# A change to a kernel

A Trainium2 kernel in Tile. Each change is traced through the code before it is run; then its result is given, and at the end why.

## The inputs

From the reference program:

~~~python
kernel_name = 'mk_cond_resid_d1_seqx_r2_324d77'
_drawn_inputs = setup_inputs
def setup_inputs(seed: int=0):
    np.random.seed(seed)
    _w = jnp.asarray
    def _rec_inputs():
        import jax
        import jax.numpy as jnp
        _rk = jax.random.key(seed)
        x = 7.22e-05 + 1 * jax.random.normal(jax.random.fold_in(_rk, 1), (16, 512, 1024), jnp.float32)
        _lenS = 512 - jax.random.randint(jax.random.fold_in(_rk, 7), (16,), 0, max(1, 512 // 4) + 1, jnp.int32)
        _lenS2 = 512 - jax.random.randint(jax.random.fold_in(_rk, 8), (16,), 0, max(1, 512 // 4) + 1, jnp.int32)
        cond_2048 = jax.random.bernoulli(jax.random.fold_in(_rk, 11), 0.5063, (16, 1024)).astype(jnp.float32)
        return (x, cond_2048)
    x, cond_2048 = _rec_inputs()
    def _L0_cond_setup():
        import jax, jax.numpy as jnp
        import numpy as np
        NH = 8
        NEG = -1e+30
        key = jax.random.key(seed)
        k1, k2, k3, k4 = jax.random.split(key, 4)
        B, D, T = (4, 512, 1024)
        x = jax.random.normal(k1, (B, D, T), dtype=jnp.float32)
        mask = jax.random.randint(k2, (B, T), 0, 2).astype(jnp.float32)
        lim = float(np.sqrt(6.0 / (D + D)))
        Wq = jax.random.uniform(k3, (D, D), dtype=jnp.float32, minval=-lim, maxval=lim)
        Wo = jax.random.uniform(k4, (D, D), dtype=jnp.float32, minval=-lim, maxval=lim)
        return {'x': x, 'mask': mask, 'Wq': Wq, 'Wo': Wo}
    _L0_cond_all = _L0_cond_setup()
    _L0_cond_in = {k: v for k, v in _L0_cond_all.items() if k in ('Wq', 'Wo')}
    del _L0_cond_all
    return {'x': x, 'cond_2048': cond_2048, 'L0_cond_Wq': _L0_cond_in['Wq'], 'L0_cond_Wo': _L0_cond_in['Wo']}
def setup_inputs(seed=0):
    import zlib
    import numpy as np
    out = dict(_drawn_inputs(seed))
    spreads = {}
    factors = {}
    for name, (base, spread) in spreads.items():
        noise = np.random.default_rng([zlib.crc32(name.encode()), seed]).standard_normal(out[name].shape)
        drawn = base * np.exp(spread * noise) if base else spread * noise
        out[name] = jnp.asarray(drawn.astype(out[name].dtype))
    for name, factor in factors.items():
        out[name] = (out[name] * factor).astype(out[name].dtype)
    return out
~~~

## The kernel

This version passes the check below. Parts that the changes do not touch are left out, as marked.

~~~python
from contextlib import ExitStack, contextmanager
import numpy as np
import concourse.bacc as bacc
import concourse.bass as bass
import concourse.tile as tile
from concourse import mybir
from concourse.bass_utils import run_bass_kernel_spmd
from concourse.masks import make_identity
F32 = mybir.dt.float32
F32R = mybir.dt.float32r
F16 = mybir.dt.float16
I32 = mybir.dt.int32
AF = mybir.ActivationFunctionType
ALU = mybir.AluOpType
AX = mybir.AxisListType
PS = bass.MemoryType.PSUM
P = 128
D = 512
T = 1024
H = 8
DK = 64
NP = H // 2
DC = D // P
TB = T // P
SCALE = 0.125
NEG = -1.0e30
C = 544
CT = C - 512
CH = C // 2
CQ = C + 2
CM = C
HG = H // 2
CI = T - 512 - 3 * P - CT
NB = TB + 1
NMIN = 384
MMAX = 60.0
MMIN = 2.0 ** -13
SX = 256.0
SW = 4096.0
XMAX = 32768.0
WMAX = 16384.0
HPO = 300
class Fast:
    def __init__(self, ctx, tc, x, x_nat, mask_t, wq_t, wo_t, out):
# ... lines 45 to 47 left out
        pool = lambda name, bufs, **k: ctx.enter_context(tc.tile_pool(name=name, bufs=bufs, **k))
# ... lines 49 to 54 left out
        self.st = {}
# ... lines 56 to 60 left out
    def sb(self, shape, dt, tag, bufs=1):
        return self.one.tile(shape, dt, tag=tag, bufs=bufs, name=tag)
    def pm(self, shape):
        return self.ps_m.tile(shape, F32, tag="m", name="pm")
    def setup(self, mask_t):
        nc, const = self.nc, self.const
        B = self.B
        fixed = self.fixed = lambda name, shape, dt=F32: const.tile(shape, dt, name=name)
# ... lines 69 to 71 left out
        nc.vector.memset(self.tri, 1.0)
        nc.gpsimd.affine_select(out=self.tri, in_=self.tri, pattern=[[1, P]], compare_op=ALU.is_gt, fill=0.0,
                                base=0, channel_multiplier=-1)
        self.on16 = fixed("on16", [P, P], F16)
        nc.vector.memset(self.on16, 1.0)
        def iota(name, shape, pattern, base=0, mult=0, dt=F32):
            t = fixed(name, shape, dt)
            nc.gpsimd.iota(t, pattern=pattern, base=base, channel_multiplier=mult,
                           allow_small_or_imprecise_dtypes=True)
            return t
        self.tok = iota("tok", [P, TB], [[P, TB]], 0, 1)
# ... lines 83 to 96 left out
    def setup2(self):
# ... lines 98 to 102 left out
        for t in (self.xh, self.xl):
            nc.gpsimd.memset(t[:, :, CM + 1:], 0.0)
        self.big = fixed("big", [P, self.B + 2])
        self.par = fixed("par", [P, 2])
        nc.vector.tensor_tensor(self.par, self.quad[:, 0:2], self.quad[:, 2:4], ALU.add)
# ... lines 108 to 112 left out
    def load(self, name, c, half=None, after=None):
        if name not in self.w:
            self.w[name] = tuple(self.fixed("w" + name + k, [P, DC, D], F16) for k in "hl")
        cols = slice(0, D) if half is None else slice(half * D // 2, (half + 1) * D // 2)
        raw = self.sb([P, D], F32, "xa", 13)[:, cols]
        self.once(self.nc.sync.dma_start(out=raw, in_=self.src[name][c * P:(c + 1) * P, cols]), after)
        self.raw[name, c, half] = raw, cols
    def split(self, name, c, half=None):
        nc = self.nc
        raw, cols = self.raw[name, c, half]
        hi, lo = (w[:, c, cols] for w in self.w[name])
        nc.scalar.activation(hi, raw, AF.Copy, scale=SW)
        nc.vector.scalar_tensor_tensor(lo, raw, SW, hi, ALU.mult, ALU.subtract)
    def slots(self, b0, b1):
        nc = self.nc
        B = b1 - b0
        NC = B * TB
# ... lines 130 to 135 left out
        pr = self.pm([P, B, TB])
        nc.tensor.matmul(pr, lhsT=self.tri, rhs=mh, start=True, stop=False)
        for s in range(1, TB):
            nc.tensor.matmul(pr[:, :, s:], lhsT=self.on16, rhs=mh[:, :, :TB - s], start=False, stop=(s == TB - 1))
# ... lines 140 to 166 left out
    def facts(self, b0, b1):
        nc = self.nc
        B = b1 - b0
# ... lines 170 to 186 left out
        pe = self.pm([P, B])
        nc.tensor.matmul(pe, lhsT=self.on16, rhs=eh, start=True, stop=True)
        nc.vector.tensor_scalar(t, pe, float(T), None, ALU.is_equal)
        nc.vector.tensor_tensor(ok, ok, t, ALU.mult)
# ... lines 191 to 213 left out
    def behind(self, *ins):
        with ExitStack() as st:
            for i in ins:
                st.enter_context(self.tc.issue_after(i))
            yield
    def once(self, dma, after):
        if after is not None:
            self.tc.add_manual_dep(dma.ins, after.name,
                                   mybir.DependencyInfo(mybir.DependencyClass.Sync, mybir.DependencyReason.DATA),
                                   reason="other transfers come first")
    def warm(self, n):
        t = self.ps_av.tile([P, P], F32, tag="av", name="warm")
        with self.behind(self.pe):
            for _ in range(n):
                self.nc.tensor.matmul(t, lhsT=self.on16, rhs=self.on16, start=True, stop=True)
    def rows(self, idx, tile):
        n = idx.shape[0]
        with self.behind(*self.pool):
            self.pool = [self.nc.gpsimd.indirect_dma_start(out=tile[:n], out_offset=None, in_=self.x,
                                                           in_offset=bass.IndirectOffsetOnAxis(ap=idx, axis=0)).ins]
        return tile
    def gather(self, b, j):
        s = self.st[b]
        if j < 4:
            s["xa"].append(self.rows(s["idx"][:, j:j + 1], self.sb([P, D], F32, "xa", 13)))
        else:
            s["xt"] = self.rows(s["idx"][:CT, 4:5], self.sb([P, D], F32, "xt"))
    def start(self, b):
        s = self.st[b] = {"xa": [], "xx": [], "v": [], "c": [], "nm": [], "corr": [], "rd": [], "xm": []}
        s["ms2"] = self.sb([P, 2 * DC], F32, "ms2", 2)
    def load_half(self, b, k, after=None):
        c, h = k // 2, k % 2
        t = self.sb([P, T // 2], F32, *((("xm", 2), ("ub", 3), ("xi", 4), ("xi", 4))[k // 2 if b < 2 else 0]))
        self.once(self.nc.sync.dma_start(out=t, in_=self.x_nat[b, c * P:(c + 1) * P, h * T // 2:(h + 1) * T // 2]), after)
        self.st[b]["xm"].append(t)
    def sum_half(self, b, k):
        s = self.st[b]
        with self.behind(*self.exp):
            self.nc.scalar.activation(s["xm"][k], s["xm"][k], AF.Copy, accum_out=s["ms2"][:, k:k + 1])
    def xsplit(self, dst, src, scaled=False):
        nc = self.nc
        with self.tc.high_priority(offset=HPO):
            if scaled:
                nc.vector.tensor_copy(self.xh[dst], src)
                self.xs = nc.vector.tensor_tensor(self.xl[dst], src, self.xh[dst], ALU.subtract).ins
            else:
                nc.scalar.activation(self.xh[dst], src, AF.Copy, scale=SX)
                self.xs = nc.vector.scalar_tensor_tensor(self.xl[dst], src, SX, self.xh[dst], ALU.mult, ALU.subtract).ins
    def range_x(self, b, c):
        nc, s = self.nc, self.st[b]
        if c == 0:
            s["top4"] = self.sb([P, DC], F32, "top4", 2)
        nc.vector.tensor_reduce(s["top4"][:, c:c + 1], self.xh[:, c, :CM + 1], AX.X, ALU.max, apply_absolute_value=True)
        if c == DC - 1:
            nc.vector.tensor_reduce(self.big[:, b:b + 1], s["top4"], AX.X, ALU.max)
    def range_w(self, name):
        wh = self.w[name][0]
        k = self.B + "qo".index(name)
        self.nc.vector.tensor_reduce(self.big[:, k:k + 1], wh, AX.XY, ALU.max, apply_absolute_value=True)
    def ranges(self):
        nc, B = self.nc, self.B
        ok = self.sb([P, B + 2], F16, "okr")
        nc.vector.tensor_scalar(ok[:, :B], self.big[:, :B], XMAX, None, ALU.is_le)
        nc.vector.tensor_scalar(ok[:, B:], self.big[:, B:], WMAX, None, ALU.is_le)
        pe = self.pm([P, B + 2])
        nc.tensor.matmul(pe, lhsT=self.on16, rhs=ok, start=True, stop=True)
        least = self.sb([P, 1], F32, "okl")
        nc.vector.tensor_reduce(least, pe, AX.X, ALU.min)
        nc.vector.tensor_scalar(least, least, float(P), None, ALU.is_equal)
        nc.vector.tensor_scalar(self.ok, self.ok, least, None, ALU.mult)
    def xt(self, b, k):
        nc, s = self.nc, self.st[b]
        n = P if k < 4 else CT
        x = s["xa"][k] if k < 4 else s["xt"]
        if b == 0:
            pt = self.ps_s.tile([P, 2, D], F32, tag="s", name="pss")[:, 0, :DC * n].rearrange("p (c n) -> p c n", c=DC)
        else:
            pt = self.pm([P, DC, n])
        for c in range(DC):
            self.pe = nc.tensor.transpose(pt[:, c, :], x[:n, c * P:(c + 1) * P], self.ident[:n, :n]).ins
        self.last_xt = self.pe
        self.xsplit((slice(None), slice(None), slice(k * P, k * P + n)), pt)
        self.last_xs = self.xs
        if k == 4:
            ms = self.sb([P, DC], F32, "ms", 2)
            m = s["ms2"].rearrange("p (c h) -> p c h", h=2)
            with self.behind(s["at"]):
                nc.vector.tensor_tensor(ms, m[:, :, 0], m[:, :, 1], ALU.add)
            nc.vector.tensor_scalar(ms, ms, SX / T, None, ALU.mult)
            self.xsplit((slice(None), slice(None), CM), ms, True)
    def query(self, b, e, g):
        nc, s = self.nc, self.st[b]
        if e == 0 and g == 0:
            s["q"] = self.sb([P, DC, CQ], F32, "q")
        cols = slice(0, CH) if g == 0 else slice(CH, CQ)
        pq = self.pm([P, CQ - CH])[:, :cols.stop - cols.start]
        wh, wl = self.w["q"]
        k = 0
        for c in range(DC):
            for w, xx in ((wh, self.xh), (wh, self.xl), (wl, self.xh)):
                nc.tensor.matmul(pq, lhsT=w[:, c, e * P:(e + 1) * P], rhs=xx[:, c, cols],
                                 start=(k == 0), stop=(k == 3 * DC - 1))
                k += 1
        nc.scalar.activation(s["q"][:, e, cols], pq, AF.Copy, scale=1.0 / (SX * SW))
        if g:
            q = s["q"][:, e, NMIN:C]
            nc.vector.tensor_tensor(q, q, s["hr"], ALU.mult)
    def qsplit(self, b, e):
# ... lines 322 to 333 left out
        nc.sync.dma_start(out=xx[up, 3, :], in_=hl[up, 0, :])
        s["xx"].append(xx)
    def squares(self, v, dst, act=False, first=False):
        nc = self.nc
        sq = self.sb([P, H, DK], F32, "tmp", 2)[:, :v.shape[1]]
        if act:
            i = nc.scalar.activation(sq, v, AF.Square).ins
            if first:
                self.exp = [i]
        else:
            nc.vector.tensor_tensor(sq, v, v, ALU.mult)
        nc.vector.tensor_reduce(dst, sq, AX.X, ALU.add)
    def value(self, b, e):
        nc, s = self.nc, self.st[b]
        if e == 0:
            s["sd"] = self.sb([P, DC, H], F32, "sd")
        pv = self.pm([P, 4, P])
        for k in range(4):
            nc.tensor.transpose(pv[:, k, :], s["q"][:, e, k * P:(k + 1) * P], self.ident)
        v = self.sb([P, 4, P], F32, "v", 6)
        nc.scalar.copy(v, pv)
        s["v"].append(v)
        self.squares(v.rearrange("p k (h d) -> p (k h) d", h=2), s["sd"][:, e, :], e < 2 if b == 0 else e == 0, b == 0)
    def value_tail(self, b, g):
        nc, s = self.nc, self.st[b]
        if g == 0:
            s["vt"] = []
            s["sdt"] = self.sb([P, H], F32, "sdt")
        q = self.sb([P, 2, HG, CT], F32, "qt")
        nc.scalar.copy(q, s["q"][:, 2 * g:2 * g + 2, 512:C].unsqueeze(2).broadcast_to([P, 2, HG, CT]))
        pv = self.pm([P, 2, P])
        for k in range(2):
            nc.tensor.transpose(pv[:, k, :], q[:, k].rearrange("p r t -> p (r t)"), self.ident)
        v = self.sb([P, HG, DK], F32, "tmp", 2)
        split = lambda t: t.rearrange("p (k h) d -> p k h d", h=2)
        nc.vector.tensor_tensor(split(v), pv.rearrange("p k (h d) -> p k h d", h=2),
                                self.par.unsqueeze(1).unsqueeze(3).broadcast_to([P, 2, 2, DK]), ALU.mult)
        self.squares(v, s["sdt"][:, HG * g:HG * g + HG], g == (b > 0), b == 0)
        t = self.sb([P, 2, HG, DK], F32R, "vt", 3)
        nc.scalar.copy(t[:, 0], v)
        nc.vector.tensor_tensor(t[:, 1], v, t[:, 0].bitcast(F32), ALU.subtract)
        s["vt"].append(t)
    def shift(self, b, g):
        self.top(b, g)
        self.bottom(b, g)
    def top(self, b, g):
        nc, s = self.nc, self.st[b]
        hs = slice(HG * g, HG * g + HG)
        sm = self.sb([P, HG], F32, "sm", 2)
        nc.vector.tensor_reduce(sm.rearrange("p (e h) -> p e h", h=2),
                                s["sd"][:, 2 * g:2 * g + 2, :].rearrange("p e (k h) -> p e h k", h=2), AX.X, ALU.max)
        nc.vector.tensor_tensor(sm, sm, s["sdt"][:, hs], ALU.max)
        pt = self.pm([HG, P])
        nc.tensor.transpose(pt, sm, self.ident)
        m = s["m"] = self.sb([HG, 1], F32, "m", 2)
        nc.vector.tensor_reduce(m, pt, AX.X, ALU.max)
    def bottom(self, b, g):
        nc, s = self.nc, self.st[b]
        m = s["m"]
        pb = self.pm([P, HG])
        s["at"] = nc.tensor.transpose(pb, m.broadcast_to([HG, P]), self.ident[:HG, :HG]).ins
        nm = self.sb([P, HG + 1], F32, "nm", 4)
        nc.vector.tensor_scalar(nm[:, :HG], pb, -SCALE, None, ALU.mult)
        t = self.sb([P, HG], F32, "nq", 2)
        nc.vector.tensor_tensor(t, nm[:, :HG], self.quad, ALU.mult)
        s["top"] = nc.vector.tensor_reduce(nm[:, HG:], t, AX.X, ALU.add).ins
        okm = self.sb([P, HG], F32, "okm")
        nc.vector.tensor_scalar(okm, nm[:, :HG], -MMAX, None, ALU.is_ge)
        nc.vector.scalar_tensor_tensor(okm, nm[:, :HG], -MMIN, okm, ALU.is_le, ALU.mult)
        ok1 = self.sb([P, 1], F32, "ok1")
        nc.vector.tensor_reduce(ok1, okm, AX.X, ALU.min)
        nc.vector.tensor_tensor(self.ok[:, b:b + 1], self.ok[:, b:b + 1], ok1, ALU.mult)
        corr = self.sb([P, HG + 1], F32, "corr", 6)
        nc.scalar.activation(corr, nm, AF.Exp)
        nc.vector.tensor_scalar(corr, corr, self.npad[:, b:b + 1], None, ALU.mult)
        s["nm"].append(nm)
        s["corr"].append(corr)
    def means(self, b):
        nc, s = self.nc, self.st[b]
        s["mq"] = self.sb([P, DC], F32, "mq", 3)
        nc.vector.tensor_scalar(s["mq"], s["q"][:, :, CM], SX, None, ALU.mult)
    def scores(self, b, p, i):
        nc, s = self.nc, self.st[b]
        if "z" not in s:
            s["z"] = self.sb([P, H, 4], F32, "z", 2)
            s["zt"] = self.sb([P, 2], F32, "zt", 2)
        if i is None:
            pt = self.ps_s.tile([P, 2, 512], F32, tag="s", name="pss")
            for a in range(2):
                for g in range(2):
                    for r in range(HG):
                        xx, k = s["xx"][2 * p + r // 2], r % 2
                        nc.tensor.matmul(pt[r * CT:(r + 1) * CT, g, :CH], lhsT=xx[:, 2 * k, 512:C],
                                         rhs=xx[:, 2 * k + a, g * CH:(g + 1) * CH], start=(a == 0), stop=(a == 1))
            t = self.sb([P, C], F32, "p", 9)
            nc.scalar.activation(t.rearrange("p (g c) -> p g c", g=2), pt[:, :, :CH], AF.Exp,
                                 bias=s["nm"][p][:, HG:], scale=SCALE, accum_out=s["zt"][:, p:p + 1])
            hi = self.sb([P, C], F32R, "c", 3)
            lo = t.bitcast(F32R)
            nc.vector.tensor_copy(hi, t)
            nc.vector.tensor_tensor(lo, t, hi.bitcast(F32), ALU.subtract)
            s["pt"] = self.sb([P, 2, C], F32R, "pt")
            half = slice(0, DK), slice(DK, P)
            for k in range(2):
                nc.sync.dma_start(out=s["pt"][half[k], k, :].bitcast(F32), in_=hi[half[k]].bitcast(F32))
                nc.sync.dma_start(out=s["pt"][half[1 - k], k, :].bitcast(F32), in_=lo[half[k]].bitcast(F32))
            return None
        xx, k = s["xx"][p // 2], p % 2
        pt = self.ps_s.tile([P, 2, 512], F32, tag="s", name="pss")
        for a in range(2):
            for g in range(2):
                nc.tensor.matmul(pt[:, g, :CH], lhsT=xx[:, 2 * k, i * P:(i + 1) * P],
                                 rhs=xx[:, 2 * k + a, g * CH:(g + 1) * CH], start=(a == 0), stop=(a == 1))
        t = self.sb([P, C], F32, "p", 9)
        self.exp = [nc.scalar.activation(t.rearrange("p (g c) -> p g c", g=2), pt[:, :, :CH], AF.Exp,
                                         bias=s["nm"][p // HG][:, p % HG:p % HG + 1], scale=SCALE,
                                         accum_out=s["z"][:, p, i:i + 1]).ins]
        return t
    def attend(self, b, p, i, ps):
        nc, s = self.nc, self.st[b]
        if i == 0:
            s["pav"] = self.ps_av.tile([P, 2, 512], F32, tag="av", name="pav")
        for g in range(2):
            for k in range(2):
                cols = slice(g * CH, (g + 1) * CH)
                if i < 4:
                    nc.tensor.matmul(s["pav"][k * DK:(k + 1) * DK, g, :CH], lhsT=s["v"][p][:, i, k * DK:(k + 1) * DK],
                                     rhs=ps[k][:, cols], start=(i == 0), stop=False)
                else:
                    nc.tensor.matmul(s["pav"][:, g, :CH], lhsT=s["vt"][p // 2][:, k, p % 2 * 2:p % 2 * 2 + 2, :],
                                     rhs=s["pt"][:, p % 2, cols], start=False, stop=(k == 1))
        if i == 4:
            c = self.sb([P, C], F32, "c", 3)
            nc.scalar.copy(c.rearrange("p (g c) -> p g c", g=2), s["pav"][:, :, :CH])
            s["c"].append(c)
    def recip(self, b, p):
        nc, s = self.nc, self.st[b]
        hs, g = slice(2 * p, 2 * p + 2), p // 2
        corr = s["corr"][g]
        r = self.sb([P, 9], F32, "r", 2)
        m = r[:, :8].rearrange("p (h k) -> p h k", k=4)
        k = 9 if p % 2 == 0 else 8
        nc.vector.tensor_tensor(m, s["z"][:, hs, :], corr[:, p % 2 * 2:p % 2 * 2 + 2].unsqueeze(2).broadcast_to([P, 2, 4]), ALU.subtract)
        if k == 9:
            nc.vector.tensor_tensor(r[:, 8:], s["zt"][:, g:g + 1], corr[:, HG:], ALU.subtract)
        nc.vector.tensor_scalar(r[:, :k], r[:, :k], 1e-35, 1.0 / SX, ALU.max, ALU.mult)
        nc.vector.reciprocal(r[:, :k], r[:, :k])
        nc.vector.tensor_tensor(m, m, self.hit[:, b, :].unsqueeze(1).broadcast_to([P, 2, 4]), ALU.mult)
        if k == 9:
            nc.vector.tensor_tensor(r[:, 8:], r[:, 8:], self.hit_t[:, b:b + 1], ALU.mult)
        pt = self.pm([9, P])
        nc.tensor.transpose(pt[:k], r[:, :k], self.ident)
        rr = self.sb([9, P], F32, "rr", 2)
        with self.tc.high_priority(offset=HPO):
            nc.vector.tensor_copy(rr[:k], pt[:k])
        rd = self.dram.tile([9, P], F32, tag="rd", name="rd")
        s["rd"].append(rd)
        nc.sync.dma_start(out=rd[:k], in_=rr[:k])
        rb = self.sb([P, C], F32, "rb", 2)
        for k in range(2):
            half = slice(k * DK, (k + 1) * DK)
            nc.sync.dma_start(out=rb[half, :512],
                              in_=rd[4 * k:4 * k + 4, :].rearrange("k t -> (k t)").unsqueeze(0).broadcast_to([DK, 512]))
            t = (2 * p + k) % HG * CT
            nc.sync.dma_start(out=rb[half, 512:], in_=s["rd"][2 * g][8:9, t:t + CT].broadcast_to([DK, CT]))
        s.setdefault("rb", {})[p] = rb
    def norm(self, b, p):
        nc, s = self.nc, self.st[b]
        group = self.group[b]
        k = b - group[0]
        o = k * CT
        if p == 0:
            s["ch"] = self.sb([P, NP, 512], F16, "ch") if b < self.B - 1 else self.xh[:, :, :512]
            s["cl"] = self.sb([P, NP, 512], F16, "cl") if b < self.B - 1 else self.xl[:, :, :512]
            if k == 0:
                s["ct"] = self.sb([P, NP, P], F16, "cth"), self.sb([P, NP, P], F16, "ctl")
            else:
                s["ct"] = self.st[b - 1]["ct"]
            th, tl = s["ct"]
            k += len(group) * CT
            nc.vector.tensor_copy(th[:, :, k], s["mq"])
            nc.vector.tensor_tensor(tl[:, :, k], s["mq"], th[:, :, k], ALU.subtract)
        th, tl = (t[:, p, o:o + CT] for t in s["ct"])
        c = s["c"][p]
        nc.vector.tensor_tensor(c, c, s["rb"][p], ALU.mult)
        nc.vector.scalar_tensor_tensor(c[:, NMIN:], s["nh"], s["mq"][:, p:p + 1], c[:, NMIN:], ALU.mult, ALU.add)
        ch, cl = s["ch"][:, p, :], s["cl"][:, p, :]
        nc.vector.tensor_copy(ch, c[:, :512])
        nc.vector.tensor_tensor(cl, c[:, :512], ch, ALU.subtract)
        nc.vector.tensor_copy(th, c[:, 512:])
        nc.vector.tensor_tensor(tl, c[:, 512:], th, ALU.subtract)
    def product(self, ch, cl, cols, po=None, es=range(DC)):
        nc = self.nc
        if po is None:
            po = self.pm([P, D])
        wh, wl = self.w["o"]
        for e in es:
            for k, (a, w) in enumerate(((ch, wh), (ch, wl), (cl, wh))):
                nc.tensor.matmul(po[:cols.stop - cols.start], lhsT=a[:, e, cols], rhs=w[:, e, :],
                                 start=(e == 0 and k == 0), stop=(e == DC - 1 and k == 2))
        return po
    def plus(self, x, po):
        self.nc.vector.scalar_tensor_tensor(x, po, 1.0 / (SX * SW), x, ALU.mult, ALU.add)
    def project(self, b, i, *part):
        s = self.st[b]
        po = self.product(s["ch"], s["cl"], slice(i * P, (i + 1) * P), *part)
        x = s["xa"][i]
        with self.tc.high_priority(offset=HPO):
            self.plus(x, po)
        self.scatter(s["idx"][:, i:i + 1], x)
    def late(self, b, j, tag="xi", bufs=4):
        s = self.st[b]
        idx = s["tails"][:len(self.group[b]) * CT] if j == 4 else s["idx"][:P if j < 8 else CI, j:j + 1]
        s.setdefault("xi", {})[j] = self.rows(idx, self.sb([P, D], F32, tag, bufs)), idx
    def project_tail(self, b, *part):
        nc, s = self.nc, self.st[b]
        group = self.group[b]
        n = len(group) * CT
        m = n if "ub" in s else n + len(group)
        po = self.product(*s["ct"], slice(0, m), *part)
        if m > n:
            us = self.sb([P, D], F32, "tmp", 2)
            nc.scalar.activation(us[n:m], po[n:m], AF.Copy, scale=1.0 / (SX * SW))
            self.spread(group, [us[k:k + 1, :] for k in range(n, m)])
        x, idx = s["xi"][4]
        self.plus(x[:n], po[:n])
        self.scatter(idx, x[:n])
    def project_means(self, b):
        nc = self.nc
        group = self.group[b]
        n = len(group)
        m = self.sb([P, 2, NP, n], F16, "um")
        for k, o in enumerate(group):
            mq = self.st[o]["mq"]
            nc.vector.tensor_copy(m[:, 0, :, k], mq)
            nc.vector.tensor_tensor(m[:, 1, :, k], mq, m[:, 0, :, k], ALU.subtract)
        po = self.product(m[:, 0], m[:, 1], slice(0, n))
        us = self.sb([P, D], F32, "tmp", 2)
        nc.scalar.activation(us[:n], po[:n], AF.Copy, scale=1.0 / (SX * SW))
        self.spread(group, [us[k:k + 1, :] for k in range(n)])
    def spread(self, group, rows):
        nc = self.nc
        ud = self.dram.tile([len(group), D], F32, tag="ud", name="ud")
        for k, row in enumerate(rows):
            nc.sync.dma_start(out=ud[k:k + 1, :], in_=row)
        for k, o in enumerate(group):
            ub = self.st[o]["ub"] = self.sb([P, D], F32, "ub", 3)
            nc.sync.dma_start(out=ub, in_=ud[k:k + 1, :].broadcast_to([P, D]))
    def rest(self, b, j):
        x, idx = self.st[b]["xi"][j]
        n = idx.shape[0]
        self.nc.vector.tensor_tensor(x[:n], x[:n], self.st[b]["ub"][:n], ALU.add)
        self.scatter(idx, x[:n])
    def scatter(self, idx, x):
        i = self.nc.gpsimd.indirect_dma_start(out=self.out, out_offset=bass.IndirectOffsetOnAxis(ap=idx, axis=0),
                                              in_=x, in_offset=None).ins
        self.tc.declare_no_dep(i, group="scatter", reason="the slots of all batches are different rows")
        self.tc.add_to_no_dep_group("scatter", i)
        self.scatters.append(i)
        self.pool = [i]
    def last(self, b, todo):
        for f in todo:
            f()
        s = self.st[b]
        self.recip(b, 3)
        pos = []
        for i in range(2):
            t = self.ps_s.tile([P, 2, D], F32, tag="s", name="pss")
            pos += [t[:, k, :] for k in range(2)]
        pos.append(self.pm([P, D]))
        for i in range(4):
            self.product(s["ch"], s["cl"], slice(i * P, (i + 1) * P), pos[i], range(3))
        self.norm(b, 3)
        tails = slice(0, len(self.group[b]) * CT)
        self.product(*s["ct"], tails, pos[4], range(1))
        for i in range(4):
            if i == 2:
                self.product(*s["ct"], tails, pos[4], range(1, 3))
            self.project(b, i, pos[i], range(3, DC))
        self.project_tail(b, pos[4], range(3, DC))
    def run(self, flag):
        B = self.B
        L = lambda f, *a: lambda: f(*a)
        S = [(p, i) for p in range(NP) for i in range(4)]
        S.insert(2, (0, None))
        S.insert(13, (1, None))
        N = len(S)
        def xt(n):
            return [(0.45, L(self.xt, n, c)) for c in range(4)] + [(0.25, L(self.xt, n, 4))]
        def query(n, e, g):
            u = [(1.37, L(self.query, n, e, g))]
            return u + [(0, L(self.qsplit, n, e))] if g else u
        def value(n, e):
            return [(0.45, L(self.value, n, e))]
        def project(o, *i):
            return [(2.6, L(self.project, o, k)) for k in i]
        self.group = {}
        ends = list(range(B - 3, -1, -3))[::-1] + [B - 1]
        tails, rests = {}, {}
        for i, e in enumerate(ends):
            g = list(range(ends[i - 1] + 1 if i else 0, e + 1))
            for k, b in enumerate(g):
                self.group[b] = g
                rests.setdefault(min(e + 1 + k, B - 1), []).append(b)
            tails[e + 1] = e
        for b in range(2):
            self.start(b)
        for c in range(DC):
            self.load("q", c, 0)
        self.slots(0, 2)
        self.warm(36)
        self.index(0)
        for j in range(5):
            self.gather(0, j)
        for k in range(2 * DC):
            self.load_half(0, k)
        for k in range(2 * DC):
            self.sum_half(0, k)
        with self.behind(self.st[0]["at"]):
            for c in range(DC):
                self.split("q", c, 0)
            self.setup2()
        self.warm(60)
        for k in range(3):
            self.xt(0, k)
            self.warm(8)
        for c in range(DC):
            self.load("q", c, 1, self.pe)
        def index1():
            with self.behind(self.last_xs):
                self.index(1)
            for j in range(5):
                self.gather(1, j)
        def shift0():
            with self.tc.high_priority(offset=HPO):
                self.shift(0, 0)
        first = query(0, 0, 0) + xt(0)[3:] + [(0, L(self.facts, 0, 2))] + query(0, 1, 0) + query(0, 0, 1)
        first += [(0, index1)] + value(0, 0) + query(0, 1, 1)[:1]
        first += [(0, L(self.split, "q", c, 1)) for c in range(DC)]
        first += [(0, lambda k=k: self.load_half(1, k, self.last_xt)) for k in range(2 * DC)]
        first += value(0, 1) + [(0, L(self.value_tail, 0, 0))] + query(0, 2, 0) + query(0, 2, 1)[:1]
        first += [(0, L(self.sum_half, 1, k)) for k in range(3)] + [(0, shift0)]
        for _, f in first:
            f()
        with self.behind(self.st[0]["top"]):
            for _, f in query(0, 1, 1)[1:] + query(0, 2, 1)[1:]:
                f()
        begin = [(1.5, lambda: None)] + query(0, 3, 0) + value(0, 2) + query(0, 3, 1) + value(0, 3)
        begin += [(0.3, L(self.value_tail, 0, 1)), (0, L(self.means, 0))]
        begin += [(0, L(self.load, "o", c)) for c in range(DC)]
        begin += [(0, L(self.range_x, 0, c)) for c in range(DC)] + [(0, L(self.range_w, "q"))]
        groups = [(g, min(h, B)) for g, h in ((2, 4), (4, 8), (8, 12), (12, 16)) if g < B]
        todo, ready, whole = [], [], []
        for b in range(B + 1):
            o, n = b - 1, b + 1
            if b == B:
                self.last(o, todo)
                break
            free, early, late = {}, [], []
            if b >= 1:
                early = [(0.1, L(self.recip, o, 3))]
                late = [(0, L(self.norm, o, 3))]
            if n < B:
                ahead = 4
                if b in tails:
                    free[0] = [L(self.late, o, 4)]
                    late += [(2.6, L(self.project_tail, o))]
                    ahead = 3
                for x in rests.get(b, []):
                    for j in range(5, 9):
                        if j < 5 + ahead:
                            free.setdefault(0, []).append(L(self.late, x, j))
                        else:
                            late.append((0, L(self.late, x, j)))
                        late.append((0, L(self.rest, x, j)))
            P_ = (lambda *i: project(o, *i)) if b else (lambda *i: [])
            tp, bt = [(0.1, L(self.top, b, 1))], [(0.1, L(self.bottom, b, 1))]
            if n < B:
                m = xt(n)[:2] + early + xt(n)[2:] + tp + query(n, 0, 0) + query(n, 0, 1) + bt + value(n, 0)
                m += query(n, 1, 0) + late + P_(0) + query(n, 1, 1) + P_(1)
                m += [(0, L(self.range_x, n, c)) for c in range(DC)]
                r = P_(2) + value(n, 1) + [(0.25, L(self.value_tail, n, 0))] + query(n, 2, 0) + query(n, 2, 1)
                r += query(n, 3, 0) + [(0.1, L(self.top, n, 0))] + value(n, 2) + query(n, 3, 1)
                r += [(0.1, L(self.bottom, n, 0))] + P_(3) + value(n, 3)
                r += [(0.25, L(self.value_tail, n, 1)), (0, L(self.means, n))]
                if b + 2 < B:
                    m += [(0.5, L(self.index, b + 2))]
                    for j in range(5):
                        r.insert(2 * j + 1, (0, L(self.gather, b + 2, j)))
                if b == 0:
                    for c in range(DC):
                        r.insert(1 + 3 * c, (0, L(self.split, "o", c)))
                m += r
            else:
                places = [("xi", 4), ("xa", 13)]
                come = [[(0, L(self.late, x, j, *places[k % 2])) for j in range(5, 9)] for k, x in enumerate(rests[b])]
                leave = [[(0, L(self.rest, x, j)) for j in range(5, 9)] for x in rests[b]]
                free[0] = [f for _, f in come[0]]
                free[3] = [L(self.late, b, 4, "xa", 13)] + [f for _, f in come[1]]
                m = early + tp + bt + [(2.6, L(self.project_means, b))] + late + leave[0] + P_(0, 1)
                for c, l in zip(come[2:] + [[]], leave[1:]):
                    m += c + l
                m += P_(2, 3)
            for g in groups:
                if b == g[0] - 1:
                    m.insert(7, (0.1, L(self.facts, *g)))
                if b == g[0] - 2:
                    m.insert(7 if b == 0 else 0, (0.1, L(self.slots, *g)))
            if b == 1:
                m.append((0, L(self.range_w, "o")))
            if b == B - 1:
                m.append((0.1, self.ranges))
            if b == 0:
                m = begin + m
            if b + 2 < B:
                self.start(b + 2)
                for k in range(2 * DC):
                    at = 3 * k // 2 + (0 if b else 4)
                    free.setdefault(at, []).append(L(self.load_half, b + 2, k))
                    free.setdefault(at + 3, []).append(L(self.sum_half, b + 2, k))
            if b == 0:
                for k in range(3, 2 * DC):
                    free.setdefault(k // 2, []).append(L(self.sum_half, 1, k))
            total = sum(c for c, _ in m)
            done, pos = 0.0, 0
            for st, (p, i) in enumerate(S):
                for f in free.get(st, []):
                    f()
                if i is None:
                    self.scores(b, p, None)
                else:
                    ps = [self.scores(b, 2 * p, i)]
                    if i == 2 and whole:
                        whole.pop()()
                    ps.append(self.scores(b, 2 * p + 1, i))
                goal = total * (st + 1) / N
                fill = []
                while pos < len(m) and (done + m[pos][0] / 2 <= goal or st == N - 1):
                    fill.append(m[pos])
                    done += m[pos][0]
                    pos += 1
                big = st >= 4 and [c >= 1 for c, _ in fill if c > 0.1][:1] == [True]
                fill = [f for _, f in fill]
                now = []
                if i in (0, 2):
                    ready, todo = todo, []
                elif i in (1, 3):
                    now, ready = ready, []
                for f in fill + now if big else now + fill:
                    f()
                if i is not None:
                    todo.append(L(self.attend, b, p, i, ps))
                if i == 3:
                    (whole if p < 3 else todo).append(L(self.attend, b, p, 4, None))
                    if p < 3:
                        free.setdefault(st + 2, []).append(L(self.recip, b, p))
                        free.setdefault(st + 5, []).append(L(self.norm, b, p))
            self.st.pop(b - 4, None)
        bad = self.const.tile([1, 1], F32, name="bad")
        self.nc.vector.tensor_reduce(bad, self.ok[0:1, :], AX.X, ALU.add)
        self.nc.vector.tensor_scalar(flag, bad, -1.0, float(B), ALU.mult, ALU.add)
def general_batch(tc, pools, consts, b, x, mask, out):
    nc = tc.nc
    big, wrk, small, ps_s, ps_t, ps_o = pools
    ident, wq, wo = consts
    bs = bass.ds(b, 1)
    xt = big.tile([P, TB, D], F32, name="g_xt")
    nc.sync.dma_start(out=xt, in_=x[bs].rearrange("o (j p) d -> p (o j) d", p=P))
    cm = big.tile([P, T], F32, name="g_cm")
    nc.scalar.dma_start(out=cm, in_=mask[bs].broadcast_to([P, T]))
    rm = small.tile([P, TB], F32, name="g_rm")
    with nc.allow_non_contiguous_dma(reason="mask by token"):
        nc.scalar.dma_start(out=rm, in_=mask[bs].rearrange("o (j p) -> p (o j)", p=P))
    neg = big.tile([P, T], F32, name="g_neg")
    nc.vector.tensor_scalar(neg, cm, -1.0, -NEG, ALU.add, ALU.mult)
    xT = big.tile([P, DC, T], F32, name="g_xT")
    for c in range(DC):
        for g in range(2):
            pt = ps_t.tile([P, 4, P], F32, name="g_pt")
            for k in range(4):
                nc.tensor.transpose(pt[:, k, :], xt[:, 4 * g + k, c * P:(c + 1) * P], ident)
            nc.vector.tensor_copy(xT[:, c, g * 512:(g + 1) * 512], pt.rearrange("p k t -> p (k t)"))
    qT = big.tile([P, DC, T], F32, name="g_qT")
    for e in range(DC):
        for g in range(2):
            pq = ps_o.tile([P, 512], F32, name="g_po")
            for c in range(DC):
                nc.tensor.matmul(pq, lhsT=wq[:, c, e * P:(e + 1) * P], rhs=xT[:, c, g * 512:(g + 1) * 512],
                                 start=(c == 0), stop=(c == DC - 1))
            nc.scalar.copy(qT[:, e, g * 512:(g + 1) * 512], pq)
    v = big.tile([P, TB, D], F32, name="g_v")
    for j in range(TB):
        pt = ps_t.tile([P, 4, P], F32, name="g_pt")
        for e in range(DC):
            nc.tensor.transpose(pt[:, e, :], qT[:, e, j * P:(j + 1) * P], ident)
        nc.vector.tensor_copy(v[:, j, :], pt.rearrange("p k t -> p (k t)"))
    for i in range(TB):
        ctx = wrk.tile([P, D], F32, name="g_ctx")
        for h in range(H):
            r0, e = (h % 2) * DK, h // 2
            ps = ps_s.tile([P, T], F32, name="g_ps")
            for g in range(2):
                nc.tensor.matmul(ps[:, g * 512:(g + 1) * 512], lhsT=qT[r0:r0 + DK, e, i * P:(i + 1) * P],
                                 rhs=qT[r0:r0 + DK, e, g * 512:(g + 1) * 512], start=True, stop=True)
            lg = wrk.tile([P, T], F32, name="g_lg")
            nc.vector.scalar_tensor_tensor(lg, ps, SCALE, cm, ALU.mult, ALU.mult)
            nc.vector.tensor_tensor(lg, lg, neg, ALU.add)
            nc.vector.tensor_scalar(lg, lg, rm[:, i:i + 1], None, ALU.mult)
            mx = small.tile([P, 1], F32, name="g_mx")
            nc.vector.tensor_reduce(mx, lg, AX.X, ALU.max)
            nmx = small.tile([P, 1], F32, name="g_nmx")
            nc.vector.tensor_scalar(nmx, mx, -1.0, None, ALU.mult)
            z = small.tile([P, 1], F32, name="g_z")
            p = wrk.tile([P, T], F32, name="g_p")
            nc.scalar.activation(p, lg, AF.Exp, bias=nmx, scale=1.0, accum_out=z)
            rz = small.tile([P, 1], F32, name="g_rz")
            nc.vector.reciprocal(rz, z)
            pT = wrk.tile([P, TB, P], F32, name="g_pT")
            for g in range(2):
                pt = ps_t.tile([P, 4, P], F32, name="g_pt")
                for k in range(4):
                    nc.tensor.transpose(pt[:, k, :], p[:, (4 * g + k) * P:(4 * g + k + 1) * P], ident)
                nc.scalar.copy(pT[:, 4 * g:4 * g + 4, :], pt)
            pc = ps_o.tile([P, DK], F32, name="g_pc")
            for j in range(TB):
                nc.tensor.matmul(pc, lhsT=pT[:, j, :], rhs=v[:, j, h * DK:(h + 1) * DK],
                                 start=(j == 0), stop=(j == TB - 1))
            nc.vector.tensor_scalar(ctx[:, h * DK:(h + 1) * DK], pc, rz, None, ALU.mult)
        cT = wrk.tile([P, 4, P], F32, name="g_cT")
        pt = ps_t.tile([P, 4, P], F32, name="g_pt")
# ... lines 864 to 866 left out
        po = ps_o.tile([P, 512], F32, name="g_po")
        for e in range(DC):
            nc.tensor.matmul(po, lhsT=cT[:, e, :], rhs=wo[:, e, :], start=(e == 0), stop=(e == DC - 1))
        ot = wrk.tile([P, D], F32, name="g_ot")
        nc.vector.tensor_tensor(ot, po, xt[:, i, :], ALU.add)
        nc.sync.dma_start(out=out[bs, i * P:(i + 1) * P, :].rearrange("o p d -> (o p) d"), in_=ot)
def general(tc, x, mask, wq_t, wo_t, out, B):
# ... lines 874 to 876 left out
    with ExitStack() as c:
        pool = lambda name, bufs, **k: c.enter_context(tc.tile_pool(name=name, bufs=bufs, **k))
# ... lines 879 to 881 left out
        ident = k.tile([P, P], F32, name="g_ident")
        make_identity(nc, ident)
        wq = k.tile([P, DC, D], F32, name="g_wq")
        nc.sync.dma_start(out=wq, in_=wq_t.rearrange("(c p) e -> p c e", p=P))
        wo = k.tile([P, DC, D], F32, name="g_wo")
# ... lines 887 to 889 left out
def attention_kernel(tc, x, x_nat, mask_t, mask, wq_t, wo_t, out):
    nc = tc.nc
    B = x.shape[0] // T
    with tc.tile_pool(name="flag", bufs=1) as fp:
        flag = fp.tile([1, 1], I32, name="flag")
# ... lines 895 to 898 left out
        with tc.If(bad > 0):
            first = nc.vector.memset(flag, 0)
            for i in fast.scatters:
                tc.add_manual_dep(first.ins, i.name, mybir.DependencyInfo(mybir.DependencyClass.Sync, mybir.DependencyReason.DATA),
                                  reason="the rows are written again")
            general(tc, x, mask, wq_t, wo_t, out, B)
def arrays_of(x, cond_2048, L0_cond_Wq, L0_cond_Wo):
    B = x.shape[0]
    return {
        "x_in": np.ascontiguousarray(np.transpose(x, (0, 2, 1))).reshape(B * T, D),
        "x_nat_in": np.ascontiguousarray(x),
        "mask_t_in": np.ascontiguousarray(np.transpose(cond_2048.reshape(B, TB, P), (2, 0, 1))),
        "mask_in": np.ascontiguousarray(cond_2048),
        "wq_in": np.ascontiguousarray(np.transpose(L0_cond_Wq)),
        "wo_in": np.ascontiguousarray(np.transpose(L0_cond_Wo)),
    }
def kernel(x, cond_2048, L0_cond_Wq, L0_cond_Wo):
    nc = bacc.Bacc("TRN2", target_bir_lowering=False, num_devices=1)
    arrays = arrays_of(x, cond_2048, L0_cond_Wq, L0_cond_Wo)
    aps = [nc.dram_tensor(n, a.shape, mybir.dt.from_np(a.dtype), kind="ExternalInput").ap() for n, a in arrays.items()]
    out = nc.dram_tensor("y_out", arrays["x_in"].shape, F32, kind="ExternalOutput").ap()
    with tile.TileContext(nc) as tc:
        attention_kernel(tc, *aps, out)
    r = run_bass_kernel_spmd(nc, [arrays], core_ids=[0])
    B, d, t = x.shape
    return np.ascontiguousarray(np.transpose(r.results[0]["y_out"].reshape(B, t, d), (0, 2, 1)))
~~~

## The check

Each version is built for the chip and then run in the instruction-level simulator with its race detector on. The run must end, and the outputs must be finite and agree with the reference within bounds. A version can fail by a data race, a semaphore race, a deadlock, NaN or inf, wrong values, a read of memory that it has not written, or a refusal by the build. The simulator fills memory that was never written with NaN and refuses most reads of bytes that still belong to an earlier tile. Tile gives a tile its slot at its first write; tiles of one tag take their slots in the order in which the code first writes them, while other ready work may be reordered; a deadlock over slots is found when the kernel is built.

## Change 1, to the kernel above

~~~diff
--- before.py
+++ after.py
@@ -425,7 +425,7 @@
                         xx, k = s["xx"][2 * p + r // 2], r % 2
                         nc.tensor.matmul(pt[r * CT:(r + 1) * CT, g, :CH], lhsT=xx[:, 2 * k, 512:C],
                                          rhs=xx[:, 2 * k + a, g * CH:(g + 1) * CH], start=(a == 0), stop=(a == 1))
-            t = self.sb([P, C], F32, "p", 9)
+            t = self.sb([P, C], F32, "p", 14)
             nc.scalar.activation(t.rearrange("p (g c) -> p g c", g=2), pt[:, :, :CH], AF.Exp,
                                  bias=s["nm"][p][:, HG:], scale=SCALE, accum_out=s["zt"][:, p:p + 1])
             hi = self.sb([P, C], F32R, "c", 3)
@@ -444,7 +444,7 @@
             for g in range(2):
                 nc.tensor.matmul(pt[:, g, :CH], lhsT=xx[:, 2 * k, i * P:(i + 1) * P],
                                  rhs=xx[:, 2 * k + a, g * CH:(g + 1) * CH], start=(a == 0), stop=(a == 1))
-        t = self.sb([P, C], F32, "p", 9)
+        t = self.sb([P, C], F32, "p", 14)
         self.exp = [nc.scalar.activation(t.rearrange("p (g c) -> p g c", g=2), pt[:, :, :CH], AF.Exp,
                                          bias=s["nm"][p // HG][:, p % HG:p % HG + 1], scale=SCALE,
                                          accum_out=s["z"][:, p, i:i + 1]).ins]
@@ -616,8 +616,9 @@
         L = lambda f, *a: lambda: f(*a)
         S = [(p, i) for p in range(NP) for i in range(4)]
         S.insert(2, (0, None))
-        S.insert(13, (1, None))
+        S.insert(12, (1, None))
         N = len(S)
+        share = [0.15 if i == 1 else 0.7 if i is None else 1.0 for _, i in S]
         def xt(n):
             return [(0.45, L(self.xt, n, c)) for c in range(4)] + [(0.25, L(self.xt, n, 4))]
         def query(n, e, g):
@@ -683,7 +684,7 @@
         begin += [(0, L(self.load, "o", c)) for c in range(DC)]
         begin += [(0, L(self.range_x, 0, c)) for c in range(DC)] + [(0, L(self.range_w, "q"))]
         groups = [(g, min(h, B)) for g, h in ((2, 4), (4, 8), (8, 12), (12, 16)) if g < B]
-        todo, ready, whole = [], [], []
+        todo, held = [], []
         for b in range(B + 1):
             o, n = b - 1, b + 1
             if b == B:
@@ -763,28 +764,23 @@
                     self.scores(b, p, None)
                 else:
                     ps = [self.scores(b, 2 * p, i)]
-                    if i == 2 and whole:
-                        whole.pop()()
                     ps.append(self.scores(b, 2 * p + 1, i))
-                goal = total * (st + 1) / N
+                goal = total * sum(share[:st + 1]) / sum(share)
                 fill = []
                 while pos < len(m) and (done + m[pos][0] / 2 <= goal or st == N - 1):
                     fill.append(m[pos])
                     done += m[pos][0]
                     pos += 1
-                big = st >= 4 and [c >= 1 for c, _ in fill if c > 0.1][:1] == [True]
-                fill = [f for _, f in fill]
-                now = []
-                if i in (0, 2):
-                    ready, todo = todo, []
-                elif i in (1, 3):
-                    now, ready = ready, []
-                for f in fill + now if big else now + fill:
+                for _, f in fill:
                     f()
+                if i == 1:
+                    for f in todo:
+                        f()
+                    todo = []
                 if i is not None:
-                    todo.append(L(self.attend, b, p, i, ps))
+                    held.append(L(self.attend, b, p, i, ps))
                 if i == 3:
-                    (whole if p < 3 else todo).append(L(self.attend, b, p, 4, None))
+                    todo, held = held + [L(self.attend, b, p, 4, None)], []
                     if p < 3:
                         free.setdefault(st + 2, []).append(L(self.recip, b, p))
                         free.setdefault(st + 5, []).append(L(self.norm, b, p))
~~~

### Trace

1. Hunks in order.
- Hunks 1 and 2: tag "p" ([P, C] F32) goes from 9 to 14 slots, at both `sb` calls.
- Hunk 3: `(1, None)` moves from index 13 to 12 of `S`; new list `share`.
- Hunk 4: `ready` and `whole` are replaced by `held`.
- Hunk 5: `goal` is weighted by `share`. All five `attend` calls of a pair run together at the next `i == 1` step, after `fill`. `recip` at `st + 2` and `norm` at `st + 5` are unchanged. Touched: tags "p", "c", "pt", "v", "vt", "r", "rb", "av", and the tiles `z`, `zt`.

2. New `S`: 0 (0,0), 1 (0,1), 2 (0,None), 3 (0,2), 4 (0,3), 5 to 8 (1,0..3), 9 (2,0), 10 (2,1), 11 (2,2), 12 (1,None), 13 (2,3), 14 to 17 (3,0..3). `share` sums to 4×0.15 + 2×0.7 + 12 = 14. Cumulative values: 1, 1.15, 1.85, 2.85, 3.85, 4.85, 5, 6, 7, 8, 8.15, 9.15, 9.85, 10.85, 11.85, 12, 13, 14.

3. Placement of `attend`. `i == 3` falls at st 4, 8, 13, 17. The groups run at st 6 (p0), 10 (p1), 15 (p2), and at st 1 of the next batch (p3), or in `last`. `recip` runs at st 6, 10, 15 and `norm` at 9, 13, 18. The loop never reaches st 18, since N = 18. In the passing code (2,3) sat at st 12 and `norm(b, 2)` at st 17. The insert at 12 pushes (2,3) to st 13, so `free[18]` holds `norm(b, 2)` and is never read. `free` is rebuilt each batch: `free, early, late = {}, [], []`.

4. Is `norm(b, 2)` called anywhere else? `late = [(0, L(self.norm, o, 3))]` and `self.norm(b, 3)` in `last` both use p = 3. No other call exists. So `norm(b, 2)` is lost for every batch, and `ch[:, 2, :]`, `cl[:, 2, :]` and `th/tl[:, 2, o:o + CT]` are never written by `norm`. `s["c"][2]` and `s["rb"][2]` are written and never read.

5. Could an earlier build error come first? Tag "pt" has one slot.
- `scores(b, 0, None)` writes it at st 2. `attend(b, 0, 4)` reads it at st 6 and `attend(b, 1, 4)` at st 10.
- `scores(b, 1, None)` rebinds `s["pt"]` at st 12, after both reads. It is read at st 15 and at st 1 of the next batch, which uses the older batch's `s`, before the new write at st 2.
The order holds.

6. `norm(o, 3)` needs `s["c"][3]`, appended at st 1. In `m`, `late` follows costs 0.9 + 0.1 + 1.15 + 0.1 + 2.74 + 0.1 + 0.45 + 1.37 = 6.9. With a total near 26, the goal at st 1 is about 26×1.15/14 = 2.1, well short of that.
For b = 15: `m = early + tp + bt + project_means(2.6) + late + ...`, with total about 0.3 + 0.1 + 2.6 + 10.4 + 0.1 = 13.4 (no `facts` insert at b = 15, so 0.3 + 2.6 + 10.4 + 0.1). The goal is 0.96 at st 0 and 1.10 at st 1. `project_means` needs 0.3 + 1.3 = 1.6, reached at st 2 with 1.77. `norm(14, 3)` therefore comes after the st 1 attends, and the index exists.

7. `s["nm"][1]` is needed at st 9 (heads 4, 5) and comes from `bt`. For b = 0, `begin` costs 1.5 + 2.74 + 0.9 + 0.3 = 5.44 and `bt` sits about 4.3 later, near 9.8 of a total near 21.8 (no projects). The goal at st 8 is half, 10.9, so `bt` is traced in time. `vt[0]` and `v[0]` exist from `first`. `recip(b, 2)` at st 15 reads `zt[:, 1]`, written at st 12.

8. Slot count of "p".
- Pair p0 writes 8 tiles over st 0 to 4, plus one at st 2, which is released after its DMAs. Pair p1 adds 4 at st 5 and 6 before the attends at st 6: 12, or 13 with the tail tile.
- At st 0 and 1 the live set is 8 from the old p3 plus 4, so 12.
- At st 15 it is 8 + 4 + the st 12 tile, so 13.
All are at most 14, with no cycle.

9. Slot count of "c" (3 slots). In the printed lines, the first writes for one batch are c3(o) at st 1, hi at st 2, c0 at st 6, c1 at st 10, hi at st 12, c2 at st 15. The missing call lowers the pressure. "rb" (2 slots): rb2 likewise has writers only, and rb3 from `early` finds a slot.

10. Space. Five more slots of 544×4 = 2176 bytes are 10880 bytes more per partition. The pools and fixed tiles are in left-out lines (`__init__`, `setup`, `setup2`, `qsplit`, `index`), so the total cannot be formed. The printed tags give a partial sum: xa 13×2048 = 26624, xt 2048, xm/ub/xi 9×2048 = 18432, weights 4×4096 = 16384, xh/xl about 8736, q 8736, v 12288, tmp 4096, vt 6144, p 30464, c 6528, pt 4352, rb 4352, ch/cl 8192, ct 2048, qt 1024. That is about 160 KB, plus the unseen `xx` tiles. The Trainium skill, "SBUF — State Buffer", gives about 208 KiB usable per partition. The printed lines do not show an overflow, though the margin is not known.

11. Tag "v" (6 slots) and "vt" (3 slots). v(b) 0 to 3 are read at st 6, 10, 15 and next st 1. `value(n, 0)` near cost 5.5 of 26 lands at about st 3, when v3(o) is already read, giving 5 live. `value(n, 1)` near 16 lands at about st 11: v2, v3 and two new ones. `value(n, 3)` at st 17 makes v3 plus four, so 5. For "vt": vt0(b) is last read at st 10, and vt1(b), vt0(n), vt1(n) make 3 at st 17. Both fit.

12. The first read of the unwritten part. At b = 1, `P_(0)` calls `project(0, 0)`, and `product` loops `for e in es` over `range(DC)` with `lhsT=a[:, e, cols]`. At e = 2 it reads `ch[:, 2, 0:128]` of the first "ch" tile. That tile's writes are `tensor_copy(ch, c[:, :512])` for p = 0, 1, 3 only. Bytes 2048 to 3071 of each partition row have no write under this tile. `project_tail(1)` later reads `th[:, 2, :]`, also unwritten. In later batches the single "ch" slot holds the same never-written range. For b = 15, `xh[:, 2, :512]` holds token data instead of context.

13. Weighing. No printed line shows a trace-time error or a slot cycle, and the space growth cannot be shown to overflow. The lost `norm(b, 2)` is certain on every schedule. Its first effect is the TensorE read of `ch[:, 2, :]` in `project(0, 0)`, memory this tile never wrote. NaN in the product and outputs would follow only if that read is let through as a NaN fill. The forecast is failure at the read of unwritten memory, with NaN as the next likely form and a refusal for space behind it.

Verdict before the run: it reads memory that it has not written, or goes out of bounds (chance of passing: 2 in 100).

### Result

The version read memory that it had not written, or went out of bounds.

~~~text
RuntimeError: Attempt to read data for sbuf tensor ch_1122 (id: 185) accessed memory that's uninitialized
~~~

## Trying a fix

Steps 3 and 4 found this fault: "ch_1122" is a "ch" tile of `norm`, and the read is that of step 12. A repair must get `norm(b, 2)` called after its group at st 15; capping its key at `N - 1` moves no other call.

~~~diff
--- before.py
+++ after.py
@@ -784,5 +784,5 @@
                     if p < 3:
                         free.setdefault(st + 2, []).append(L(self.recip, b, p))
-                        free.setdefault(st + 5, []).append(L(self.norm, b, p))
+                        free.setdefault(min(st + 5, N - 1), []).append(L(self.norm, b, p))
             self.st.pop(b - 4, None)
         bad = self.const.tile([1, 1], F32, name="bad")
~~~

`norm(b, 2)` runs at st 17, after `recip(b, 2)` and the append of c2 at st 15, so all four parts of `ch`, `cl` and the tails are written. c2 and rb2 now gain readers: c2's slot is free again before c0 of the next batch needs it, and rb2 before its next reuse. No tile is added. A hidden slot cycle or a wrong value from the regrouped attends remains possible but looks unlikely. Chance of passing: 86 in 100.

The patched version passed the check.

The run confirms that capping the key closes the fault, and that the build finds room and no slot cycle with `norm(b, 2)` back; the patched version was not run on a chip. The patch cures the fault and keeps all of the change. It gives up one step of distance between `recip(b, 2)` and `norm(b, 2)`. By the code, filing under `st + 4` would also put the last key at st 17, moving all three deferred `norm` calls; that form was not run.

## Why change 1 failed

The rule comes from the code: `for st, (p, i) in enumerate(S)` reads `free.get(st, [])` only for existing steps, so work filed past the last one is dropped silently. Before the change the largest key was exactly the last step.

The code settles harm on a chip (not run): the output projection would take stale SBUF bytes in place of the context of heads 4 and 5, unless `bad > 0` makes `general` rewrite the rows.

The trace in hindsight. Steps 3, 4 and 12 decided it. Three steps hold false statements, none affecting the cause.
- Step 6: "total about 0.3 + 0.1 + 2.6 + 10.4 + 0.1 = 13.4"; those terms give 13.5. The true total, 0.3 + 2.6 + 10.4 + 0.1, is 13.4.
- Step 7: "`bt` sits about 4.3 later, near 9.8"; it is 2.05 + 0.1 + 2.74 = 4.89, plus 0.1 for `slots` (no `facts` is inserted at b = 0), so `bt` starts at 10.43, still under the st 8 goal of about 10.9.
- Step 12: "`th[:, 2, :]`, also unwritten" at `project_tail(1)`; columns 64 and 65 are written at p = 0.

Step 10 rested on left-out lines. The builds settle space, and the patched version settles slot cycles with `norm(b, 2)` in place.

To carry over. When an entry of a step list is moved, added or removed, recompute the index of every step that defers work to `st + k` and check that each target is below the loop's length, or that the work is run after the loop; then find the writer of each slice that the later matmul reads.
